# A change to a kernel

A Trainium2 kernel in raw Bass. Each change is traced through the code before it is run; then its result is given, and at the end why.

## The inputs

From the reference program:

~~~python
kernel_name = 'mk_xattn_ffn_d1_seqx_r4_3cdfb0'
~~~

The reference program's inputs, by name, type and shape:

~~~text
x: float32 [128, 128, 256]
ctx_1024: float32 [128, 128, 256]
L0_xattn_Wq: float32 [256, 256]
L0_xattn_bq: float32 [256]
L0_xattn_Wk: float32 [256, 256]
L0_xattn_bk: float32 [256]
L0_xattn_Wv: float32 [256, 256]
L0_xattn_bv: float32 [256]
L0_xattn_Wo: float32 [256, 256]
L0_xattn_bo: float32 [256]
L0_ffn_W1: float32 [256, 128]
L0_ffn_b1: float32 [128]
L0_ffn_W2: float32 [128, 8]
L0_ffn_b2: float32 [8]
L0_ffn_expert_W: float32 [8, 256, 256]
L0_ffn_expert_b: float32 [8, 256]
~~~

## The kernel

This version passes the check below. Parts that the changes do not touch are left out, as marked.

~~~python
import concourse.bass as bass
from concourse import mybir
from contextlib import ExitStack
F32 = mybir.dt.float32
BF16 = mybir.dt.bfloat16
U32 = mybir.dt.uint32
I32 = mybir.dt.int32
ALU = mybir.AluOpType
ACT = mybir.ActivationFunctionType
AX = mybir.AxisListType
GT = 4
def build(nc, x, xT, ctx, wq, bq, wk, bk, wv, bv, wo, bo, w1, b1, w2, b2, we, be, out):
    TILES, P, D = x.shape
    KC = D // P
    E = we.shape[0]
    FF = w1.shape[1]
    C = 64
    R = 32
    RG = P // R
    HD = R // 2
    PAIRS = D // R
    N = GT * P
# ... lines 23 to 27 left out
    ROW = D + 4
    MEAN, RSTD, TOKEN = D, D + 2, D + 3
# ... lines 30 to 34 left out
    QUAD = 4
    BATCH = 2 * QUAD
    TABLE_STEPS = range(9, STEPS - 1, 2)
# ... lines 38 to 47 stand in the diff
        def sb(name, shape, dt=F32):
            return stack.enter_context(nc.sbuf_tensor(name, shape, dt))
        def banks(name, count):
            return stack.enter_context(nc.psum_tensor(name, [P, count, 512], F32))
        def sem(name):
            return stack.enter_context(nc.semaphore(name))
# ... lines 54 to 59 left out
        tri = sb("tri", [P, P])
        before = sb("before", [P, P], BF16)
        ones = sb("ones", [P, P], BF16)
        causal = sb("causal", [P, 3, C])
        carry = sb("carry", [P, KC * N])
        neg_half = sb("neg_half", [P, 1])
        average = sb("average", [P, P])
        eps_col = sb("eps_col", [P, 1])
        iota_m8 = sb("iota_m8", [P, E])
        expert_base = sb("expert_base", [P, E], BF16)
# ... lines 70 to 73 left out
        bias_q = sb("bias_q", [P, KC])
        bias_k = sb("bias_k", [P, KC])
        bias_v = sb("bias_v", [P, D])
        bias_o = sb("bias_o", [P, D])
        bias_1 = sb("bias_1", [FF, 1])
        bias_2 = sb("bias_2", [P, E])
        bias_e = sb("bias_e", [P, E, D])
        wq_sb = sb("wq_sb", [P, KC, D])
        wk_sb = sb("wk_sb", [P, KC, D])
        wv_sb = sb("wv_sb", [P, KC, D])
        wo_sb = sb("wo_sb", [P, KC, D])
        w1_sb = sb("w1_sb", [P, KC, FF])
        w2_sb = sb("w2_sb", [FF, E])
        we_sb = sb("we_sb", [P, KC, E, D])
        x_in = sb("x_in", [P, 2, GT, D])
        x_res = sb("x_res", [P, 2, GT, D])
        ctxT = sb("ctxT", [P, 2, KC, N])
# ... lines 91 to 95 left out
        x_T = sb("x_T", [P, KC, N])
        ex = sb("ex", [P, KC, N])
        pos = sb("pos", [P, KC, N])
        qp = sb("qp", [P, KC, N])
        kp = sb("kp", [P, 2, KC, N])
        qsel = sb("qsel", [P, 2, KC, 2, N])
        vsel = sb("vsel", [P, 2, GT, PAIRS, 2, R])
# ... lines 103 to 115 left out
        first = sb("first", [P, GT])
# ... lines 117 to 124 left out
        taken_sum = sb("taken_sum", [1, E + 1])
# ... lines 126 to 131 left out
        sc0 = stage[:, 4 * KC * 512:].rearrange("p (t g h s q) -> p t g h s q", t=GT // 2, g=RG, h=KC, s=2)
        rows2 = sb("rows2", [P, RING, ROW])
        x3T = sb("x3T", [P, 2, QUAD, D])
# ... lines 135 to 144 stand in the diff
        s_qsel = [sem("s_qsel0"), sem("s_qsel1")]
        s_bucket = [sem("s_bucket0"), sem("s_bucket1")]
        s_pad = sem("s_pad")
        s_wmean = sem("s_wmean")
        s_wcent = sem("s_wcent")
# ... lines 150 to 152 left out
        s_st1 = sem("s_st1")
# ... lines 154 to 156 left out
        s_xT = sem("s_xT")
        s_scales = sem("s_scales")
        s_scale = sem("s_scale")
        s_xs = sem("s_xs")
        s_q = sem("s_q")
        s_qe = sem("s_qe")
        s_qp = sem("s_qp")
        s_k = sem("s_k")
        s_ke = sem("s_ke")
        s_kp = sem("s_kp")
        s_v = sem("s_v")
        s_vs = sem("s_vs")
# ... lines 169 to 175 left out
        s_sc = sem("s_sc")
# ... lines 177 to 179 left out
        s_o = sem("s_o")
# ... lines 181 to 191 left out
        s_x2T = sem("s_x2T")
        s_h = sem("s_h")
        s_hT = sem("s_hT")
# ... lines 195 to 212 left out
        def product_at(i):
            at = D * (i % 2)
# ... lines 215 to 217 left out
        def n(t, per=1, k=0):
            i, d = t
            return 2 * per * i + per * d + k
        def held(eng, value):
            return value if isinstance(value, int) else eng.to_reg(value)
        def half(t):
            i, d = t
            return i + d // 2
        def slot(t):
            return t[1] % 2
# ... lines 228 to 243 left out
        def load_table(eng_type, table, held_values):
            first = BATCH * table
            for at in range(first, SLOTS if table == TABLES else first + BATCH, QUAD):
                held_values.extend(nc.values_load_multi_w_load_instructions(
                    (row_of if eng_type == mybir.EngineType.SP else expert_of)[0:1, at:at + QUAD], [eng_type],
                    min_val=0, max_val=SPARE if eng_type == mybir.EngineType.SP else E - 1,
# ... lines 250 to 255 stand in the diff
        def of_x_tokens(t):
            return x.rearrange("(i v t) p n -> i v (t p) n", v=2, t=GT)[half(t), slot(t), :, :]\
                .rearrange("(p c) n -> p c n", c=GT)
        def of_xT(t):
            return xT[group_no(t), :, :].rearrange("p (k n) -> p k n", k=KC)
        def of_ctx(t):
            return ctx.rearrange("(i v) p (k n) -> i v p k n", v=2, k=KC)[bass.ds(half(t), 1), slot(t), :, :, :]\
                .rearrange("o p k n -> (o p) k n")
        def quarters(t):
            for g in range(RG):
                for s in range(2):
# ... lines 267 to 285 stand in the diff
                sp.dma_start(bias_e[:, :, :],
                             be.rearrange("(o e) n -> o e n", o=1).to_broadcast((P, E, D))).then_inc(s_eld, 16)
                sp.wait_ge(s_const, POOL_MADE)
                sp.dma_start(buckets[SPARE:SPARE + P, :], pad_row[:, :]).then_inc(s_spare, 16)
            first_rows = []
            def load_slots(slots):
                if slots and slots[0] % BATCH == 0 and slots[0] < BATCH * TABLES:
                    table = table_of(slots[0])
                    routed = TABLE_STEPS[table] - STAGES
                    sp.wait_ge(s_bucket[routed % 2], 16 * GT * (routed // 2 + 1))
                    sp.wait_ge(s_bucket[1 - routed % 2], 16 * GT * ((routed + 1) // 2))
                    sp.wait_ge(s_tab, TAB * table + TAB)
                    load_table(mybir.EngineType.SP, table, first_rows)
                for i in slots:
                    r = i % RING
                    if i >= RING:
# ... lines 302 to 319 stand in the diff
                        sp.wait_ge(s_const, POOL_MADE)
                        sp.wait_ge(s_x1, added)
# ... lines 322 to 340 stand in the diff
            sp.wait_ge(s_spare, 16)
            sp.wait_ge(s_tab, TAB * TABLES + TAB)
# ... lines 343 to 345 left out
            for e in range(E):
                sp.dma_start(buckets[bass.ds(pads[e], P), :], pad_row[:, :]).then_inc(s_pad, 16)
            for s in range(2):
                sp.wait_ge(s_bucket[s], 16 * GT * (NG // 2))
            sp.wait_ge(s_pad, 16 * E)
# ... lines 351 to 354 left out
        def _(pool):
# ... lines 356 to 364 left out
            pool.iota(iota_m8[:, :], pattern=[[1, E]], base=-E, channel_multiplier=0,
                      allow_small_or_imprecise_dtypes=True).then_inc(s_const, 1)
            pool.iota(tokens[:, :], pattern=[[P, TILES]], base=0, channel_multiplier=1).then_inc(s_const, 1)
            pool.iota(pad_at[:, :], pattern=[[CAP, E]], base=0, channel_multiplier=0,
                      allow_small_or_imprecise_dtypes=True).then_inc(s_const, 1)
            pool.iota(slot_no[:, :], pattern=[[1, LAST]], base=0, channel_multiplier=0,
                      allow_small_or_imprecise_dtypes=True).then_inc(s_const, 1)
            pool.memset(taken[:, :], 0.0).then_inc(s_const, 1)
            pool.wait_ge(s_const, 14)
            pool.affine_select(out=ident[:, :], in_=ident[:, :], compare_op=ALU.not_equal, fill=1.0,
                               base=0, pattern=[[-1, P]], channel_multiplier=1).then_inc(s_const, 1)
            pool.affine_select(out=tri[:, :], in_=tri[:, :], compare_op=ALU.is_ge, fill=0.0,
                               base=0, pattern=[[1, P]], channel_multiplier=-1).then_inc(s_const, 1)
# ... lines 378 to 387 stand in the diff
                pool.wait_ge(s_mv2, n(merge, k=1))
                if group_no(merge) >= 1:
                    pool.wait_ge(s_x2n, n(merge, 4))
                    pool.wait_ge(s_rstd2, n(merge))
                pool.tensor_tensor(ve2[:, :], row[:, slot(merge), :, MEAN + 1], column(eps_col),
                                   ALU.add).then_inc(s_ve2, 1)
                pool.wait_ge(s_ve2, n(merge, k=1))
                pool.tensor_tensor(row[:, slot(merge), :, RSTD], ve2[:, :], column(neg_half),
                                   ALU.pow).then_inc(s_rstd2, 1)
                pool.tensor_copy(row[:, slot(merge), :, TOKEN].bitcast(U32),
# ... lines 398 to 411 left out
            def step(j, load, norm, project, attend, merge, route):
# ... lines 413 to 420 left out
                if norm:
                    pool.wait_ge(s_xT, 16 * n(norm, k=1))
                    pool.wait_ge(s_scale, 16 * n(norm, k=1))
                    pool.tensor_tensor(x_T[:, :, :], x_T[:, :, :],
                                       scale[:, :].rearrange("p (o n) -> p o n", o=1).to_broadcast((P, KC, N)),
                                       ALU.mult).then_inc(s_xs, 1)
# ... lines 427 to 431 left out
                if attend:
                    pool.wait_ge(s_zinv, n(attend, k=1))
# ... lines 434 to 439 stand in the diff
                                       ALU.add).then_inc(s_xb, 1)
                if route and j < STEPS - 1:
                    scatter_rows(route)
                if load:
                    pool.wait_ge(s_mv1, n(load, k=1))
                    if group_no(load) >= 1:
                        pool.wait_ge(s_rstd1, n(load))
                    pool.tensor_tensor(ve1[:, :], mv1[:, :, 1], column(eps_col), ALU.add).then_inc(s_ve1, 1)
                    pool.wait_ge(s_ve1, n(load, k=1))
# ... lines 449 to 454 stand in the diff
                scatter(quad)
            for r in range(RING):
# ... lines 457 to 468 stand in the diff
                for pair in range(len(slots) // 2):
                    i = slots[2 * pair]
# ... lines 471 to 473 left out
                    act.activation(x3T[:, i // QUAD % 2, 2 * pair:2 * pair + 2, :],
                                   turned_at(i)[0].rearrange("p (o n) -> p o n", n=D), ACT.Copy).then_inc(s_x3T, 1)
            def step(j, load, norm, project, attend, merge, route):
                if norm:
                    act.wait_ge(s_scales, 16 * n(norm, k=1))
                    if group_no(norm) >= 1:
# ... lines 480 to 491 stand in the diff
                    if group_no(merge) >= 1:
                        act.wait_ge(s_x2Tp, n(merge))
                    for t in range(GT):
                        act.activation(x2n[:, t, :], row[:, slot(merge), t, 0:D], ACT.Identity,
                                       scale=row[:, slot(merge), t, RSTD:RSTD + 1]).then_inc(s_x2n, 1)
                if merge:
                    act.wait_ge(s_x2Tp, n(merge, k=1))
                    if group_no(merge) >= 1:
                        act.wait_ge(s_h, n(merge))
                    act.activation(x2T[:, :, :], b_a[:, :, :], ACT.Copy).then_inc(s_x2T, 1)
                if norm:
                    first_queries(norm, 0)
                if merge:
# ... lines 505 to 510 stand in the diff
                    first_queries(norm, 1)
                if project:
                    act.wait_ge(s_z, n(project, k=1))
                    if group_no(project) >= 1:
                        act.wait_ge(s_att, n(project, 2))
                    act.activation(u[:, :], z[:, :], ACT.Ln).then_inc(s_ln, 1)
                    act.wait_ge(s_ln, n(project, k=1))
                    act.activation(u[:, :], u[:, :], ACT.Exp, scale=-1.0).then_inc(s_zinv, 1)
                if load:
                    act.wait_ge(s_rstd1, n(load, k=1))
                    if group_no(load) >= 2:
                        act.wait_ge(s_scale, 16 * n(load, k=-1))
                    act.dma_start(scales[slot(load), :].rearrange("(p c) -> p c", c=GT), rstd1[:, :])\
# ... lines 524 to 528 left out
        def _(dve):
            dve.memset(one_e[:, :], 1.0).then_inc(s_cst, 1)
            dve.memset(causal[:, :, :], 1.0).then_inc(s_cst, 1)
# ... lines 532 to 556 stand in the diff
                return small.rearrange("p (t o) -> p t o", o=1).to_broadcast((P, GT, E))
            def per_expert(small):
                return small.rearrange("p (o e) -> p o e", o=1).to_broadcast((P, GT, E))
            def masked(dst, mask, t, done):
                dve.tensor_tensor(dst.rearrange("p g h s q -> p g (h s) q"),
# ... lines 562 to 567 stand in the diff
                    dve.wait_ge(s_qsel[1 - slot(norm)], 128 * half((norm[0], norm[1] + 1)))
                dve.wait_ge(s_qe, n(norm, 4, 2 * h + 2))
                dve.scalar_tensor_tensor(qp[:, h, :], ex[:, h, :], 1.0, pos[:, h, :], ALU.min, ALU.add)\
                    .then_inc(s_qp, 1)
# ... lines 572 to 577 left out
            def per_slot(small, slots):
                return small.rearrange("p (o e) -> p o e", o=1).to_broadcast((1, slots, E))
# ... lines 580 to 587 left out
            def fill_table(table, up):
                first = BATCH * table
# ... lines 590 to 642 left out
            def step(j, load, norm, project, attend, merge, route):
# ... lines 644 to 670 left out
                if attend:
                    if group_no(attend) >= 1:
                        dve.wait_ge(s_o, n(attend))
# ... lines 674 to 676 left out
                if merge:
                    if group_no(merge) >= 1:
                        dve.wait_ge(s_mv2, n(merge))
                    dve.wait_ge(s_x1, n(merge, 2, 2))
# ... lines 681 to 710 stand in the diff
                        masked(sc0[:, t, :, :, :, :], 2, t, s_mc)
                add_bias(extra_slots_of(j))
                add_products(extra_slots_of(j))
                if attend:
                    dve.wait_ge(s_zprod, n(attend, k=1))
                    dve.scalar_tensor_tensor(u[:, :], z[:, :], 2.0, u[:, :], ALU.subtract, ALU.mult,
                                             reverse0=True).then_inc(s_u, 1)
                if project:
                    if attend:
                        dve.wait_ge(s_u, n(attend, k=1))
                    dve.wait_ge(s_qp, n(project, 2, 2))
                    dve.tensor_tensor_scan(z[:, :], carry[:, :], qp[:, :, :].rearrange("p k n -> p (k n)"), 0.0,
                                           ALU.mult, ALU.add).then_inc(s_z, 1)
                if 5 <= j < 5 + E // 2:
                    centre(j - 5)
                if load:
                    if group_no(load) >= 1:
                        dve.wait_ge(s_mv1, n(load))
                    dve.wait_ge(s_x[slot(load)], 16 * half(load) + 16)
# ... lines 730 to 735 stand in the diff
                if j in TABLE_STEPS:
                    fill_table(TABLE_STEPS.index(j), False)
                if attend:
                    dve.wait_ge(s_o, n(attend, k=1))
                    if group_no(attend) >= 1:
                        dve.wait_ge(s_y, n(attend, 2))
                    dve.wait_ge(s_u, n(attend, k=1))
                    for b in range(2):
                        dve.tensor_tensor(attT[:, :, :].rearrange("p k (a b n) -> p k a b n", a=2, b=2)[:, :, :, b, :],
                                          b_b[:, b, :].rearrange("p (k a n) -> p k a n", k=KC, a=2),
                                          u[:, :].rearrange("p (k a b n) -> p k a b n", k=KC, a=2, b=2)[:, :, :, b, :],
                                          ALU.mult).then_inc(s_att, 1)
                if merge:
# ... lines 749 to 764 left out
                    if group_no(merge) >= 1:
                        dve.wait_ge(s_hots, n(merge))
                    dve.tensor_tensor(onehot[:, :, :], per_expert(iota_m8[:, :]), per_tile(first[:, :]), ALU.is_equal)\
# ... lines 768 to 771 left out
            def skewed(block_of_heads):
                flat = block_of_heads.rearrange("p a s r -> p (a s r)")
                return bass.AP(tensor=flat.tensor, offset=flat.offset,
# ... lines 775 to 781 stand in the diff
                for t in range(GT):
                    last = dve.bn_aggr(mv1[:, t, :], st1[:, t, :])
                last.then_inc(s_mv1, 1)
            def aggregate2(merge):
                stats = held(dve, n(merge, 4, 4))
                dve.wait_ge(s_cst, MADE)
                dve.wait_ge(s_st2, stats)
                for t in range(GT):
                    last = dve.bn_aggr(row[:, slot(merge), t, MEAN:MEAN + 2], st2[:, t, :])
                last.then_inc(s_mv2, 1)
            schedule(step)
            for at, quad in enumerate(TAIL):
                add_bias(quad)
                if at:
                    add_products(TAIL[at - 1])
# ... lines 797 to 811 stand in the diff
                for t in range(GT):
                    for k in range(KC):
                        last = pe.transpose(dst[:, k, P * t:P * t + P], src[:, t, P * k:P * k + P], ident[:, :])
                return last
            def channels_first(dst, w, rows, h):
                for k in range(KC):
                    last = pe.matmul(dst, w[:, k, P * h:P * h + P], rows[:, k, :], start=(k == 0), stop=(k == KC - 1))
                return last
            def tokens_first(dst, lhsT, w, t):
# ... lines 821 to 826 stand in the diff
                for h in range(KC):
                    for g in range(RG):
                        last = pe.matmul(b_s[:, g, 256 * t + 128 * h:256 * t + 128 * h + 128],
                                         kp[strip(g), a, h, at:at + P], qsel[strip(g), a, h, :, at + C:at + P],
                                         start=True, stop=True)
                return last
            def early_scores(attend, pair):
                a = slot(attend)
                for h in range(KC):
                    for odd in range(2):
                        for g in range(RG):
                            at = P * (2 * pair + odd)
                            last = pe.matmul(b_s[C * odd:C * odd + C, g, 256 * pair + 128 * h:256 * pair + 128 * h + 128],
# ... lines 840 to 850 left out
            def early_sums(attend, pair):
                d = slot(attend)
                for h in range(KC):
                    for s in range(2):
                        for g in range(RG):
                            for odd in range(2):
                                last = pe.matmul(
# ... lines 858 to 861 left out
            def logit_products():
                for t in range(GT):
                    last = pe.matmul(b_s[:, 0, E * t:E * t + E], hT[:, P * t:P * t + P], w2_sb[:, :],
# ... lines 865 to 872 left out
            def turn(slots):
                for i in slots:
                    r = i % RING
                    pe.wait_ge(s_rows2[r], 16 * (i // RING) + 16)
                    into, at = turned_at(i)
                    for k in range(KC):
                        last = pe.transpose(into[:, at + P * k:at + P * k + P], rows2[:, r, P * k:P * k + P], ident[:, :])
                    if i % 2:
                        last.then_inc(s_x3Tp, 1)
            def multiply(slots):
                for i in slots:
# ... lines 884 to 890 left out
                    for k in range(KC):
                        last = pe.matmul(product_at(i), x3T[:, i // QUAD % 2, i % QUAD, P * k:P * k + P],
# ... lines 893 to 895 left out
            def ranks(last_group):
# ... lines 897 to 901 left out
                for t in range(GT - 1):
                    pe.matmul(b_a[:, 1, E * (t + 1):GT * E], ones[:, :],
                              onehot[:, t:t + 1, :].to_broadcast((P, GT - 1 - t, E)), start=False, stop=False)
                for t in range(GT):
                    pe.matmul(out_of, ones[:, :], onehots[:, t:t + 1, :].to_broadcast((P, GT, E)),
# ... lines 907 to 909 left out
                    counted += [onehot[:, t, :] for t in range(GT)]
                for at, hot in enumerate(counted):
# ... lines 912 to 955 stand in the diff
                if extra_slots_of(j):
                    pe.wait_ge(s_place, n(route, k=1))
# ... lines 958 to 960 left out
                if merge:
                    pe.wait_ge(s_x2n, n(merge, 4, 4))
                    if project:
                        pe.wait_ge(s_ke, n(project, 4, 4))
                    turned(b_a, x2n).then_inc(s_x2Tp, 1)
                if attend:
                    if project:
                        pe.wait_ge(s_vs, n(project, 2, 2))
                    elif merge:
                        pe.wait_ge(s_x1, n(merge, 2, 2))
                    if extra_slots_of(j):
# ... lines 972 to 984 stand in the diff
                if merge:
                    pe.wait_ge(s_x2T, n(merge, k=1))
# ... lines 987 to 993 stand in the diff
                    expert_means(j - 5)
                if slots_of(j):
                    if not attend:
                        pe.wait_ge(s_mc, 2 * NG)
# ... lines 998 to 1007 stand in the diff
                multiply(slots_of(j)[2:4])
                if merge:
                    pe.wait_ge(s_hT, n(merge, k=1))
# ... lines 1011 to 1015 left out
                if attend:
                    for b in range(2):
                        pe.wait_ge(s_att, n(attend, 2, 1 + b))
                        for t in range(b, GT, 2):
                            last = tokens_first(b_b[:, b, D * (t // 2):D * (t // 2) + D], attT, wo_sb, t)
# ... lines 1021 to 1065 left out
~~~

## The check

Each version is built for the chip and then run in the instruction-level simulator with its race detector on. The run must end, and the outputs must be finite and agree with the reference within bounds. A version can fail by a data race, a semaphore race, a deadlock, NaN or inf, wrong values, a read of memory that it has not written, or a refusal by the build. The simulator fills memory that was never written with NaN and refuses most reads of bytes that still belong to an earlier tile.

## Change 1, to the kernel above

~~~diff
--- before.py
+++ after.py
@@ -38,10 +38,15 @@
     TABLES = len(TABLE_STEPS)
     LAST = SLOTS - BATCH * TABLES
     CAP_BLOCKS = CAP // P
-    WEIGHTS = 16 * 14
+    KEY_WEIGHTS = 16 * 3
+    VALUE_WEIGHTS = 16 * 2
+    QUERY_WEIGHTS = 16 * 3
+    WEIGHTS = 16 * 6
     EXPERTS = 16 * (E + 1)
-    POOL_MADE = 22
-    MADE = 13
+    POOL_MADE = 18
+    ZEROED = 2
+    MADE = 11
+    AHEAD = 2
     ROUND = 1.5 * (1 << 23)
     TAB = 13
     with ExitStack() as stack:
@@ -135,10 +140,15 @@
         b_s = banks("b_s", RG)
         b_a = banks("b_a", 2)
         b_b = banks("b_b", 2)
+        s_wk = sem("s_wk")
+        s_wv = sem("s_wv")
+        s_wq = sem("s_wq")
         s_wld = sem("s_wld")
         s_eld = sem("s_eld")
         s_const = sem("s_const")
         s_cst = sem("s_cst")
+        s_qzero = sem("s_qzero")
+        s_vzero = sem("s_vzero")
         s_x = [sem("s_xin0"), sem("s_xin1")]
         s_xr = [sem("s_xr0"), sem("s_xr1")]
         s_ctx = [sem("s_ctx0"), sem("s_ctx1")]
@@ -250,6 +260,10 @@
                     skip_runtime_bounds_check_because="the tables are computed on the chip within these bounds")[1])
         def group_no(t):
             return 2 * t[0] + t[1] if isinstance(t[0], int) else NG
+        def in_place(project):
+            return project if project and group_no(project) >= AHEAD else None
+        def ahead(norm):
+            return norm if norm and group_no(norm) < AHEAD else None
         def of_x(t):
             return x.rearrange("(i v t) p n -> i v p t n", v=2, t=GT)[bass.ds(half(t), 1), slot(t), :, :, :]\
                 .rearrange("o p t n -> (o p) t n")
@@ -267,19 +281,21 @@
                     yield slice(R * g + HD * s, R * g + HD * (s + 1)), s
         @block.sync
         def _(sp):
-            def load_weights():
-                for dst, w in ((wq_sb, wq), (wk_sb, wk), (wv_sb, wv), (wo_sb, wo)):
-                    sp.dma_start(dst[:, :, :], w.rearrange("(k p) n -> p k n", p=P)).then_inc(s_wld, 16)
-                sp.dma_start(w1_sb[:, :, :], w1.rearrange("(k p) n -> p k n", p=P)).then_inc(s_wld, 16)
+            def load_rows(load):
+                sp.dma_start(x_in[:, slot(load), :, :], of_x_tokens(load)).then_inc(s_x[slot(load)], 16)
+            def load_context(norm):
+                sp.dma_start(ctxT[:, slot(norm), :, :], of_ctx(norm)).then_inc(s_ctx[slot(norm)], 16)
+            def load_first(first, second):
+                load_context(first)
+                sp.dma_start(wv_sb[:, :, :], wv.rearrange("(k p) n -> p k n", p=P)).then_inc(s_wv, 16)
+                sp.dma_start(x_T[:, :, :], of_xT(first)).then_inc(s_xT, 16)
+                load_rows(second)
+                load_context(second)
+                sp.dma_start(wo_sb[:, :, :], wo.rearrange("(k p) n -> p k n", p=P)).then_inc(s_wld, 16)
                 sp.dma_start(w2_sb[:, :], w2).then_inc(s_wld, 16)
-                for dst, b in ((bias_q, bq), (bias_k, bk)):
-                    for k in range(KC):
-                        sp.dma_start(dst[:, k:k + 1],
-                                     b[P * k:P * k + P].rearrange("(p o) -> p o", o=1)).then_inc(s_wld, 16)
-                for dst, b, wide in ((bias_v, bv, D), (bias_o, bo, D), (bias_2, b2, E)):
+                for dst, b, wide in ((bias_o, bo, D), (bias_2, b2, E)):
                     sp.dma_start(dst[:, :],
                                  b.rearrange("(o n) -> o n", o=1).to_broadcast((P, wide))).then_inc(s_wld, 16)
-                sp.dma_start(bias_1[:, :], b1.rearrange("(n o) -> n o", o=1)).then_inc(s_wld, 16)
             def load_experts():
                 for e in range(E):
                     sp.dma_start(we_sb[:, :, e, :], we[e, :, :].rearrange("(k p) n -> p k n", p=P)).then_inc(s_eld, 16)
@@ -302,18 +318,15 @@
                         sp.wait_ge(s_outs[r], 16 * (i // RING))
                     sp.dma_start(rows2[:, r, :], buckets[bass.ds(first_rows.pop(0), P), :]).then_inc(s_rows2[r], 16)
             def step(j, load, norm, project, attend, merge, route):
-                if load:
-                    if group_no(load) >= 2:
-                        sp.wait_ge(s_st1, n(load, 4, -4))
-                    sp.dma_start(x_in[:, slot(load), :, :], of_x_tokens(load)).then_inc(s_x[slot(load)], 16)
-                    if group_no(load) == 0:
-                        load_weights()
-                if norm:
-                    if group_no(norm) >= 2:
-                        sp.wait_ge(s_v, n(norm, 2, -2))
-                    sp.dma_start(ctxT[:, slot(norm), :, :], of_ctx(norm)).then_inc(s_ctx[slot(norm)], 16)
-                    if group_no(norm) == 1:
-                        load_experts()
+                if load and group_no(load) == 0:
+                    load_rows(load)
+                    load_first(load, (0, 1))
+                if load and group_no(load) >= 2:
+                    sp.wait_ge(s_st1, n(load, 4, -4))
+                    load_rows(load)
+                if norm and group_no(norm) >= AHEAD:
+                    sp.wait_ge(s_v, n(norm, 2, -2))
+                    load_context(norm)
                 if attend:
                     if group_no(attend) >= 2:
                         added = held(sp, n(attend, 2, -2))
@@ -322,19 +335,22 @@
                     sp.dma_start(x_res[:, slot(attend), :, :], of_x(attend)).then_inc(s_xr[slot(attend)], 16)
                 for quad in (extra_slots_of(j), slots_of(j)):
                     load_slots(quad)
-                if load:
-                    if group_no(load) >= 1:
-                        sp.wait_ge(s_q, n(load, 2))
+                if load and group_no(load) >= 1:
+                    sp.wait_ge(s_q, n(load, 2))
                     sp.dma_start(x_T[:, :, :], of_xT(load)).then_inc(s_xT, 16)
                 if norm:
                     free = held(sp, n(norm, k=-1))
                     made = held(sp, n(norm, 2, 2))
                     if group_no(norm) >= 2:
                         sp.wait_ge(s_sc, free)
+                    else:
+                        sp.wait_ge(s_qzero, group_no(norm) + 1)
                     sp.wait_ge(s_qp, made)
                     for rows, s in quarters(norm):
                         sp.dma_start(qsel[rows, slot(norm), :, s, :], qp[rows, :, :])\
                             .then_inc(s_qsel[slot(norm)], 16)
+                if norm and group_no(norm) == AHEAD:
+                    load_experts()
             schedule(step)
             for quad in TAIL[:1]:
                 load_slots(quad)
@@ -378,10 +394,7 @@
             pool.affine_select(out=before[:, :], in_=before[:, :], compare_op=ALU.is_gt, fill=0.0,
                                base=0, pattern=[[1, P]], channel_multiplier=-1).then_inc(s_const, 1)
             pool.memset(pad_row[:, TOKEN:TOKEN + 1].bitcast(U32), NOBODY).then_inc(s_const, 1)
-            for v in range(2):
-                pool.memset(qsel[:, v, :, :, :], 0.0).then_inc(s_const, 1)
-                pool.memset(vsel[:, v, :, :, :, :], 0.0).then_inc(s_const, 1)
-            pool.wait_ge(s_wld, WEIGHTS)
+            pool.memset(qsel[:, 0, :, :, :], 0.0).then_inc(s_qzero, 1)
             def column(col):
                 return col[:, :].to_broadcast((P, GT))
             def scale2(merge):
@@ -434,6 +447,8 @@
                     pool.tensor_tensor(z[:, :], z[:, :], u[:, :], ALU.mult).then_inc(s_zprod, 1)
                     for quad in (extra_slots_of(j - 1), slots_of(j - 1)):
                         scatter(quad)
+                    if group_no(attend) == 0:
+                        pool.wait_ge(s_wld, WEIGHTS)
                     pool.wait_ge(s_xr[slot(attend)], 16 * half(attend) + 16)
                     pool.tensor_tensor(x_res[:, slot(attend), :, :], x_res[:, slot(attend), :, :],
                                        bias_o[:, :].rearrange("p (o n) -> p o n", o=1).to_broadcast((P, GT, D)),
@@ -449,6 +464,8 @@
                     if group_no(load) >= 1:
                         pool.wait_ge(s_scales, 16 * n(load))
                     pool.tensor_tensor(rstd1[:, :], ve1[:, :], column(neg_half), ALU.pow).then_inc(s_rstd1, 1)
+                    if group_no(load) == 0:
+                        pool.memset(qsel[:, 1, :, :, :], 0.0).then_inc(s_qzero, 1)
             schedule(step)
             scatter(slots_of(STEPS - 1))
             for quad in TAIL:
@@ -457,12 +474,31 @@
                 pool.wait_ge(s_outs[r], 16 * ((SLOTS - r + RING - 1) // RING))
         @block.scalar
         def _(act):
+            act.dma_start(wk_sb[:, :, :], wk.rearrange("(k p) n -> p k n", p=P)).then_inc(s_wk, 16)
+            for k in range(KC):
+                act.dma_start(bias_k[:, k:k + 1],
+                              bk[P * k:P * k + P].rearrange("(p o) -> p o", o=1)).then_inc(s_wk, 16)
+            act.dma_start(wq_sb[:, :, :], wq.rearrange("(k p) n -> p k n", p=P)).then_inc(s_wq, 16)
             act.preload_act_table_set("natural_log_exp_and_others")
-            act.wait_ge(s_wld, WEIGHTS)
+            act.dma_start(bias_v[:, :], bv.rearrange("(o n) -> o n", o=1).to_broadcast((P, D))).then_inc(s_wv, 16)
+            for k in range(KC):
+                act.dma_start(bias_q[:, k:k + 1],
+                              bq[P * k:P * k + P].rearrange("(p o) -> p o", o=1)).then_inc(s_wq, 16)
+            act.dma_start(w1_sb[:, :, :], w1.rearrange("(k p) n -> p k n", p=P)).then_inc(s_wld, 16)
+            act.dma_start(bias_1[:, :], b1.rearrange("(n o) -> n o", o=1)).then_inc(s_wld, 16)
+            def keys(group, h, queries_before):
+                if group_no(group) == 0:
+                    act.wait_ge(s_wk, KEY_WEIGHTS)
+                act.wait_ge(s_k, n(group, 2, h + 1))
+                if queries_before:
+                    act.wait_ge(s_qp, queries_before)
+                act.activation(ex[:, h, :], b_a[:, h, :], ACT.Exp, bias=bias_k[:, h:h + 1]).then_inc(s_ke, 1)
+                act.activation(pos[:, h, :], b_a[:, h, :], ACT.Relu, bias=bias_k[:, h:h + 1]).then_inc(s_ke, 1)
             def first_queries(norm, h):
+                if group_no(norm) == 0:
+                    act.wait_ge(s_wq, QUERY_WEIGHTS)
                 act.wait_ge(s_q, n(norm, 2, h + 1))
-                if group_no(norm) >= 1:
-                    act.wait_ge(s_kp, n(norm, 2, h - 1))
+                act.wait_ge(s_kp, n(norm, 2, h + 1 if ahead(norm) else h - 1))
                 act.activation(ex[:, h, :], b_a[:, h, :], ACT.Exp, bias=bias_q[:, h:h + 1]).then_inc(s_qe, 1)
                 act.activation(pos[:, h, :], b_a[:, h, :], ACT.Relu, bias=bias_q[:, h:h + 1]).then_inc(s_qe, 1)
             def turn_out(slots):
@@ -480,12 +516,12 @@
                         act.wait_ge(s_xs, n(norm))
                     act.dma_start(scale[:, :], scales[slot(norm):slot(norm) + 1, :].to_broadcast((P, N)))\
                         .then_inc(s_scale, 16)
-                if project:
+                if ahead(norm):
                     for h in range(KC):
-                        act.wait_ge(s_k, n(project, 2, h + 1))
-                        act.wait_ge(s_qp, n(project, 2, h + 1))
-                        act.activation(ex[:, h, :], b_a[:, h, :], ACT.Exp, bias=bias_k[:, h:h + 1]).then_inc(s_ke, 1)
-                        act.activation(pos[:, h, :], b_a[:, h, :], ACT.Relu, bias=bias_k[:, h:h + 1]).then_inc(s_ke, 1)
+                        keys(norm, h, n(norm, 2, h - 1) if group_no(norm) else 0)
+                if in_place(project):
+                    for h in range(KC):
+                        keys(project, h, n(project, 2, h + 1))
                 turn_out(extra_slots_of(j))
                 if merge:
                     act.wait_ge(s_rstd2, n(merge, k=1))
@@ -505,6 +541,8 @@
                     act.wait_ge(s_h, n(merge, k=1))
                     if group_no(merge) >= 1:
                         act.wait_ge(s_lg, n(merge))
+                    if group_no(merge) == 0:
+                        act.wait_ge(s_wld, WEIGHTS)
                     act.activation(hT[:, :], b_a[0:FF, 1, :], ACT.Relu, bias=bias_1[:, :]).then_inc(s_hT, 1)
                 turn_out(slots_of(j))
                 if norm:
@@ -532,25 +570,28 @@
             dve.memset(carry[:, :], 1.0).then_inc(s_cst, 1)
             dve.wait_ge(s_cst, 3)
             dve.memset(carry[:, :].rearrange("p (t n) -> p t n", n=P)[:, :, 0:1], 0.0).then_inc(s_cst, 1)
-            dve.wait_ge(s_const, POOL_MADE)
-            dve.tensor_copy(causal[C:P, 0, :], tri[C:P, C:P]).then_inc(s_cst, 1)
-            dve.tensor_copy(causal[0:C, 1, :], tri[0:C, 0:C]).then_inc(s_cst, 1)
-            dve.tensor_copy(causal[0:C, 2, :], tri[0:C, 0:C]).then_inc(s_cst, 1)
-            dve.tensor_copy(causal[C:P, 2, :], tri[C:P, C:P]).then_inc(s_cst, 1)
-            for at, step_by in ((0, 2.0 * P), (P // 2, 2.0)):
-                dve.tensor_scalar(expert_base[at:at + P // 2, :], iota_m8[at:at + P // 2, :], float(E), step_by,
-                                  ALU.add, ALU.mult).then_inc(s_cst, 1)
-            dve.memset(taken_sum[:, :], 0.0).then_inc(s_cst, 1)
-            dve.wait_ge(s_wld, WEIGHTS)
-            dve.wait_ge(s_wmean, 1)
-            dve.tensor_tensor(wq_sb[:, :, :], wq_sb[:, :, :],
-                              b_s[:, 0, 0:D].rearrange("p (o n) -> p o n", o=1).to_broadcast((P, KC, D)),
-                              ALU.subtract).then_inc(s_cst, 1)
-            dve.wait_ge(s_wmean, 2)
-            dve.tensor_tensor(w1_sb[:, :, :], w1_sb[:, :, :],
-                              b_s[:, 1, 0:FF].rearrange("p (o n) -> p o n", o=1).to_broadcast((P, KC, FF)),
-                              ALU.subtract).then_inc(s_cst, 1)
-            dve.wait_ge(s_cst, MADE)
+            dve.memset(vsel[:, 0, :, :, :, :], 0.0).then_inc(s_vzero, 1)
+            def constants():
+                dve.wait_ge(s_const, POOL_MADE)
+                dve.tensor_copy(causal[C:P, 0, :], tri[C:P, C:P]).then_inc(s_cst, 1)
+                dve.tensor_copy(causal[0:C, 1, :], tri[0:C, 0:C]).then_inc(s_cst, 1)
+                dve.tensor_copy(causal[0:C, 2, :], tri[0:C, 0:C]).then_inc(s_cst, 1)
+                dve.tensor_copy(causal[C:P, 2, :], tri[C:P, C:P]).then_inc(s_cst, 1)
+                for at, step_by in ((0, 2.0 * P), (P // 2, 2.0)):
+                    dve.tensor_scalar(expert_base[at:at + P // 2, :], iota_m8[at:at + P // 2, :], float(E), step_by,
+                                      ALU.add, ALU.mult).then_inc(s_cst, 1)
+                dve.memset(taken_sum[:, :], 0.0).then_inc(s_cst, 1)
+                dve.memset(vsel[:, 1, :, :, :, :], 0.0).then_inc(s_vzero, 1)
+            def centre_queries():
+                dve.wait_ge(s_wmean, 1)
+                dve.tensor_tensor(wq_sb[:, :, :], wq_sb[:, :, :],
+                                  b_s[:, 0, 0:D].rearrange("p (o n) -> p o n", o=1).to_broadcast((P, KC, D)),
+                                  ALU.subtract).then_inc(s_wcent, 1)
+            def centre_router():
+                dve.wait_ge(s_wmean, 2)
+                dve.tensor_tensor(w1_sb[:, :, :], w1_sb[:, :, :],
+                                  b_s[:, 1, 0:FF].rearrange("p (o n) -> p o n", o=1).to_broadcast((P, KC, FF)),
+                                  ALU.subtract).then_inc(s_wcent, 1)
             def of_mask(which):
                 return causal[:, which, :].rearrange("p (o q) -> p o q", o=1)
             def per_tile(small):
@@ -562,6 +603,27 @@
                                   b_s[:, :, 256 * t:256 * t + 256].rearrange("p g (a q) -> p g a q", q=C),
                                   causal[:, mask, :].rearrange("p (o a q) -> p o a q", o=1, a=1)
                                   .to_broadcast((P, RG, 2 * KC, C)), ALU.mult).then_inc(done, 1)
+            def keys(group, h):
+                dve.wait_ge(s_ke, n(group, 4, 2 * h + 2))
+                if h == 0 and group_no(group) >= 2:
+                    dve.wait_ge(s_sc, n(group, k=-1))
+                dve.scalar_tensor_tensor(kp[:, slot(group), h, :], ex[:, h, :], 1.0, pos[:, h, :],
+                                         ALU.min, ALU.add).then_inc(s_kp, 1)
+            def values(group):
+                if group_no(group) == 0:
+                    dve.wait_ge(s_wv, VALUE_WEIGHTS)
+                if group_no(group) < 2:
+                    dve.wait_ge(s_vzero, group_no(group) + 1)
+                for b in range(2):
+                    dve.wait_ge(s_v, n(group, 2, b + 1))
+                    if b == 0 and group_no(group) >= 2:
+                        dve.wait_ge(s_o, n(group, k=-1))
+                    for t in range(2):
+                        last = dve.tensor_tensor(
+                            skewed(vsel[:, slot(group), 2 * b + t, :, :, :]),
+                            b_b[:, b, D * t:D * t + D].rearrange("p (a s c) -> p a s c", s=2, c=HD),
+                            bias_v[:, :].rearrange("p (a s c) -> p a s c", s=2, c=HD), ALU.add)
+                    last.then_inc(s_vs, 1)
             def queries(norm, h):
                 if h == 0 and group_no(norm) >= 1:
                     dve.wait_ge(s_z, n(norm))
@@ -681,30 +743,23 @@
                     for t in range(GT):
                         dve.bn_stats(st2[:, t, :], row[:, slot(merge), t, 0:D]).then_inc(s_st2, 1)
                     aggregate2(merge)
-                if project:
-                    dve.wait_ge(s_ke, n(project, 4, 2))
-                    if group_no(project) >= 2:
-                        dve.wait_ge(s_sc, n(project, k=-1))
-                    dve.scalar_tensor_tensor(kp[:, slot(project), 0, :], ex[:, 0, :], 1.0, pos[:, 0, :],
-                                             ALU.min, ALU.add).then_inc(s_kp, 1)
+                if in_place(project):
+                    keys(project, 0)
                 if attend:
                     dve.wait_ge(s_sb, n(attend, k=1))
                     for t in range(2):
                         masked(sc1[:, 2 + t, :, :, :, :], t, t, s_mb)
-                if project:
-                    dve.wait_ge(s_ke, n(project, 4, 4))
-                    dve.scalar_tensor_tensor(kp[:, slot(project), 1, :], ex[:, 1, :], 1.0, pos[:, 1, :],
-                                             ALU.min, ALU.add).then_inc(s_kp, 1)
-                    for b in range(2):
-                        dve.wait_ge(s_v, n(project, 2, b + 1))
-                        if b == 0 and group_no(project) >= 2:
-                            dve.wait_ge(s_o, n(project, k=-1))
-                        for t in range(2):
-                            last = dve.tensor_tensor(
-                                skewed(vsel[:, slot(project), 2 * b + t, :, :, :]),
-                                b_b[:, b, D * t:D * t + D].rearrange("p (a s c) -> p a s c", s=2, c=HD),
-                                bias_v[:, :].rearrange("p (a s c) -> p a s c", s=2, c=HD), ALU.add)
-                        last.then_inc(s_vs, 1)
+                if in_place(project):
+                    keys(project, 1)
+                    values(project)
+                if ahead(norm):
+                    keys(norm, 0)
+                    if group_no(norm) == 0:
+                        centre_queries()
+                    keys(norm, 1)
+                    values(norm)
+                if ahead(norm) and group_no(norm) == 1:
+                    centre_router()
                 if attend:
                     dve.wait_ge(s_sc, n(attend, k=1))
                     for t in range(2):
@@ -730,6 +785,8 @@
                     for t in range(GT):
                         dve.bn_stats(st1[:, t, :], x_in[:, slot(load), t, :]).then_inc(s_st1, 1)
                     aggregate1(load)
+                    if group_no(load) == 0:
+                        constants()
                 if norm:
                     queries(norm, 0)
                 add_bias(slots_of(j))
@@ -775,7 +832,6 @@
                                ap=[list(flat.ap[0]), [2 * R, PAIRS], [R + HD, 2], [1, HD]])
             def aggregate1(load):
                 stats, used = held(dve, n(load, 4, 4)), held(dve, n(load))
-                dve.wait_ge(s_cst, MADE)
                 dve.wait_ge(s_st1, stats)
                 if group_no(load) >= 1:
                     dve.wait_ge(s_ve1, used)
@@ -797,15 +853,10 @@
             add_products(TAIL[-1])
         @block.tensor
         def _(pe):
-            pe.wait_ge(s_const, POOL_MADE)
-            pe.wait_ge(s_wld, WEIGHTS)
-            for k in range(KC):
-                last = pe.matmul(b_s[:, 0, 0:D], average[:, :], wq_sb[:, k, :], start=(k == 0), stop=(k == KC - 1))
-            last.then_inc(s_wmean, 1)
-            for k in range(KC):
-                last = pe.matmul(b_s[:, 1, 0:FF], average[:, :], w1_sb[:, k, :], start=(k == 0), stop=(k == KC - 1))
-            last.then_inc(s_wmean, 1)
-            pe.wait_ge(s_cst, MADE)
+            def column_means(dst, w):
+                for k in range(KC):
+                    last = pe.matmul(dst, average[:, :], w[:, k, :], start=(k == 0), stop=(k == KC - 1))
+                last.then_inc(s_wmean, 1)
             def strip(g):
                 return slice(R * g, R * g + R)
             def turned(dst, src):
@@ -821,6 +872,17 @@
                 for k in range(KC):
                     last = pe.matmul(dst, lhsT[:, k, P * t:P * t + P], w[:, k, :], start=(k == 0), stop=(k == KC - 1))
                 return last
+            def keys(group, h):
+                a = slot(group)
+                if h == 0:
+                    pe.wait_ge(s_ctx[a], 16 * half(group) + 16)
+                channels_first(b_a[:, h, :], wk_sb, ctxT[:, a, :, :], h).then_inc(s_k, 1)
+            def values(group):
+                a = slot(group)
+                for t in range(GT):
+                    last = tokens_first(b_b[:, t // 2, D * (t % 2):D * (t % 2) + D], ctxT[:, a, :, :], wv_sb, t)
+                    if t % 2:
+                        last.then_inc(s_v, 1)
             def late_scores(attend, first, t):
                 a = slot(attend)
                 at = P * (first + t)
@@ -912,44 +974,75 @@
                     last = pe.matmul(b_a[:, 1, GT * E:GT * E + E], ones[:, :], hot, start=(at == 0),
                                      stop=(at == len(counted) - 1))
                 return last
+            def queries_product(norm, h, merge, project):
+                if h == 0:
+                    pe.wait_ge(s_xs, n(norm, k=1))
+                    if group_no(norm) == 0:
+                        pe.wait_ge(s_wcent, 1)
+                    if merge:
+                        pe.wait_ge(s_x2T, n(merge, k=1))
+                    elif ahead(norm):
+                        pe.wait_ge(s_ke, n(norm, 4, 4))
+                    else:
+                        pe.wait_ge(s_qe, n(norm, 4))
+                        pe.wait_ge(s_ke, n(project, 4, 4))
+                elif merge:
+                    pe.wait_ge(s_hT, n(merge, k=1))
+                channels_first(b_a[:, h, :], wq_sb, x_T, h).then_inc(s_q, 1)
             def step(j, load, norm, project, attend, merge, route):
                 if attend:
-                    keys = held(pe, n(attend, 2, 2))
+                    made_keys = held(pe, n(attend, 2, 2))
                     if slots_of(j - 1):
                         pe.wait_ge(s_sums, slots_of(j - 1)[-1] + 1)
                     if 5 <= j - 1 < 5 + E // 2:
                         pe.wait_ge(s_centred, j - 5)
-                    pe.wait_ge(s_const, POOL_MADE)
-                    pe.wait_ge(s_kp, keys)
+                    pe.wait_ge(s_kp, made_keys)
+                    if group_no(attend) == 0:
+                        pe.wait_ge(s_wcent, 2)
                     pe.wait_ge(s_qsel[slot(attend)], 128 * half(attend) + 128)
                     late_scores(attend, 0, 0)
                     late_scores(attend, 0, 1).then_inc(s_sa, 1)
-                if project:
-                    a = slot(project)
-                    pe.wait_ge(s_ctx[a], 16 * half(project) + 16)
+                if ahead(norm):
+                    if group_no(norm) == 0:
+                        pe.wait_ge(s_wk, KEY_WEIGHTS)
+                    else:
+                        pe.wait_ge(s_qe, n(norm, 4))
+                    keys(norm, 0)
+                    keys(norm, 1)
+                    if group_no(norm) == 0:
+                        pe.wait_ge(s_const, POOL_MADE)
+                        pe.wait_ge(s_wq, QUERY_WEIGHTS)
+                        column_means(b_s[:, 0, 0:D], wq_sb)
+                        pe.wait_ge(s_wv, VALUE_WEIGHTS)
+                    else:
+                        pe.wait_ge(s_vs, n(norm, 2))
+                    values(norm)
+                    if group_no(norm) == 1:
+                        pe.wait_ge(s_wld, WEIGHTS)
+                        column_means(b_s[:, 1, 0:FF], w1_sb)
+                if in_place(project):
                     pe.wait_ge(s_qe, n(project, 4, 4))
-                    channels_first(b_a[:, 0, :], wk_sb, ctxT[:, a, :, :], 0).then_inc(s_k, 1)
+                    keys(project, 0)
                     if route:
                         pe.wait_ge(s_place, n(route, k=1))
-                    channels_first(b_a[:, 1, :], wk_sb, ctxT[:, a, :, :], 1).then_inc(s_k, 1)
+                    keys(project, 1)
                 elif route:
                     pe.wait_ge(s_place, n(route, k=1))
+                if norm and attend and not in_place(project):
+                    queries_product(norm, 0, merge, project)
                 if attend:
                     masked = held(pe, n(attend, 2, 2))
-                    pe.wait_ge(s_const, POOL_MADE)
                     pe.wait_ge(s_ma, masked)
                     late_scores(attend, 2, 0)
                     late_scores(attend, 2, 1).then_inc(s_sb, 1)
-                if project:
+                if in_place(project):
                     if merge:
                         pe.wait_ge(s_x1, n(merge, 2, 2))
-                    for t in range(GT):
-                        last = tokens_first(b_b[:, t // 2, D * (t % 2):D * (t % 2) + D], ctxT[:, a, :, :], wv_sb, t)
-                        if t % 2:
-                            last.then_inc(s_v, 1)
+                    values(project)
+                if norm and attend and not in_place(project):
+                    queries_product(norm, 1, merge, project)
                 if attend:
                     masked = held(pe, n(attend, 2, 2))
-                    pe.wait_ge(s_const, POOL_MADE)
                     pe.wait_ge(s_mb, masked)
                     early_scores(attend, 0)
                     early_scores(attend, 1).then_inc(s_sc, 1)
@@ -972,13 +1065,8 @@
                         pe.wait_ge(s_sums, extra_slots_of(j)[-1] + 1)
                     for t in range(2):
                         late_sums(attend, t)
-                if norm:
-                    pe.wait_ge(s_xs, n(norm, k=1))
-                    if merge:
-                        pe.wait_ge(s_x2T, n(merge, k=1))
-                    elif project:
-                        pe.wait_ge(s_ke, n(project, 4, 4))
-                    channels_first(b_a[:, 0, :], wq_sb, x_T, 0).then_inc(s_q, 1)
+                if norm and (in_place(project) or not attend):
+                    queries_product(norm, 0, merge, project)
                 if attend:
                     for t in range(2, GT):
                         late_sums(attend, t)
@@ -987,7 +1075,6 @@
                     channels_first(b_a[0:FF, 1, :], w1_sb, x2T, 0).then_inc(s_h, 1)
                 if attend:
                     masked = held(pe, n(attend, 2, 2))
-                    pe.wait_ge(s_const, POOL_MADE)
                     pe.wait_ge(s_mc, masked)
                 if 5 <= j < 5 + E // 2:
                     pe.wait_ge(s_eld, EXPERTS)
@@ -998,10 +1085,8 @@
                     turn(slots_of(j))
                 if attend:
                     early_sums(attend, 0)
-                if norm:
-                    if merge:
-                        pe.wait_ge(s_hT, n(merge, k=1))
-                    channels_first(b_a[:, 1, :], wq_sb, x_T, 1).then_inc(s_q, 1)
+                if norm and (in_place(project) or not attend):
+                    queries_product(norm, 1, merge, project)
                 multiply(slots_of(j)[0:2])
                 if attend:
                     early_sums(attend, 1).then_inc(s_o, 1)
~~~

### Trace

1. Hunks in order.
- Constants: WEIGHTS splits into KEY 48, VALUE 32, QUERY 48, WEIGHTS 96; POOL_MADE 22 to 18; MADE 13 to 11; AHEAD = 2.
- Semaphores: s_wk, s_wv, s_wq, s_qzero, s_vzero are new. Helpers `in_place` and `ahead` are new.
- sync: `load_first` carries ctxT, wv, x_T, x_in slot 1, wo, w2, bias_o, bias_2; x_T, qsel and expert loads are re-conditioned.
- pool: qsel memsets count on s_qzero; the s_wld wait moves to the first attend.
- scalar: issues wk, wq, w1 and biases; `keys` is added; `first_queries` gets new waits on ex and pos.
- vector: vsel memsets, `constants`, two centrings on s_wcent, `keys`, `values`; the MADE wait leaves `aggregate1`.
- tensor: prologue removed; `column_means` (b_s), `keys` (b_a), `values` (b_b), `queries_product` (b_a) added, some of them earlier in the step.

2. Counts, with KC = 2. s_wk gets wk and two bias_k columns, 48. s_wv gets wv and bias_v, 32. s_wq gets wq and two bias_q, 48. s_wld gets wo, w2, bias_o, bias_2, w1, bias_1, 96. Two queues feed s_wld, but every wait takes the full total. The pool reaches 14, then three selects and the pad_row memset give 18. Vector: 3 + 1 + 4 + 2 + 1 = 11. All constants match.

3. Stages. The x_T load for `load` waits `s_q >= n(load, 2)`, the previous group's queries, so norm is one step behind load. The old scalar keys waited on `s_qp` for project before that step's queries, so project is one behind norm. Attend needs zinv of a group whose Ln runs at the end of the project step, so it is one later. Thus step 1 has norm 0; step 2 has load 2, norm 1, project 0; step 3 has load 3, norm 2, project 1, attend 0.

4. Do x_T, x_in and ctxT survive the early loads? x_T group 0 counts 16 in `load_first`; group 1 waits s_q 2. x_in slot 0 for group 2 waits s_st1 at n(load,4,-4) = 4. ctxT slot 0 for group 2 waits s_v 2, which is both of group 0's value increments. These buffers are closed.

5. Zeroing. Group 0's qsel DMAs wait s_qzero 1, group 1's wait 2; later groups wait s_sc. `values` waits s_vzero 1 or 2, and the second vsel memset sits in `constants` in step 0, before group 1's values. Closed. The queries' centred weights are covered by `s_wcent >= 1` on the tensor queue. Late scores into b_s wait `s_wcent >= 2`, after both readers of the means.

6. Can step 1 stick? Tensor: keys(0), means of wq after POOL_MADE 18 and s_wq 48, then values after s_wv 32. Vector: keys(0,0), centre_queries after s_wmean 1, keys(0,1), values. Scalar keys(0) has queries_before 0. Queries wait s_xs 1, s_wcent 1, s_ke 4. No edge points back, so the step drains.

7. Step 2, group 1. Tensor waits s_qe 4, then overwrites b_a. Scalar keys wait s_k 3 and 4, and `queries_before` = n(norm,2,h-1) = 1, 2, so group 0's vector reads of ex[h] are finished. `first_queries` then waits s_kp 3, 4. Values wait s_vs 2. The buffers ex, b_a and b_b are ordered here.

8. Step 3, group 2: who orders the reuse of ex? Vector's last reader of ex[:, 0] is `queries(norm, 0)` for group 1, in step 2: `dve.scalar_tensor_tensor(qp[:, h, :], ex[:, h, :], 1.0, pos[:, h, :]...)`, counting s_qp to 3. The next writer is scalar's `first_queries` for group 2: `act.activation(ex[:, h, :], b_a[:, h, :], ACT.Exp, ...)`. Its waits are s_q n(norm,2,1) = 5 and, since ahead(norm) is None, s_kp n(norm,2,-1) = 3.

9. Does s_kp 3 imply that read? Group 1's kp is now made in step 2 by `keys(norm, 0)`, above the load block and above `queries(norm, 0)`. It was formerly made in step 3, from scalar keys that waited `s_qp, n(project, 2, h + 1)`. For project 1 `in_place` is None, so scalar issues no such wait in step 3. s_kp 3 proves nothing about s_qp 3.

10. Does s_q 5 imply it? Tensor in step 3 waits s_kp 2, s_wcent 2, s_qsel[0] 128 (group 0), then runs late scores and `queries_product(norm, 0, ...)`: s_xs 3, s_qe 8, s_ke 8. s_qe 8 is scalar's own write of group 1's queries, not vector's read. s_wcent 2 comes before the queries in vector's step 2. The wait on s_ma, which would follow vector's step 2, stands after this product.

11. Does s_xs 3 carry it? It needs s_xT 48 and s_scale 48. The x_T load for group 2 waits s_q 4 only, and stands in sync's step 2 before the `s_qp, made` wait. The scale comes from rstd1 of load 2, from mv1, which vector issues before `queries(norm, 0)`. Pool's left-out lines before its norm block are not shown, but no printed edge passes through s_qp there.

12. Scalar's remaining waits include, at the end of step 2, s_z 1 for project 0. The scan is above the load block in vector's step, so before group 1's queries. s_rstd1 3 likewise. No printed chain leads from the s_qp 3 increment to scalar's write of ex[:, 0] or pos[:, 0]. Separate engines give no order; the Trainium skill's architecture page states that engines run in parallel and synchronise only through semaphores.

13. The h = 1 half closes: its tensor product follows `s_ma, masked`, which vector issues in step 3, after both query instructions of step 2. From group 3 on, in-place keys wait s_qp again. So only group 2, half 0, is open.

14. Forecast: no deadlock or count fault appears. The fault met first is an unordered write-after-read on ex[:, 0] and pos[:, 0] between vector's group 1 queries and scalar's group 2 queries, which a race detector should report. Left-out lines could still hide an edge, for example in pool's queue.

Verdict before the run: it fails with a data race (chance of passing: 14 in 100).

### Result

The version failed with a data race.

~~~text
RaceCondition: Single-core race (core 0)
WRITE(ex) without proper synchronization with prior op READ(ex) which is DVE instruction #55, but this WRITE is only synchronized with DVE instructions through #54.
Prior Instruction I-5122 : DVE TensorScalarPtr wait:S[s_qe]>=6 out=[dt.float32@qp_set:[[1024, 128], [1, 512]]] in=[dt.float32@ex_set:[[1024, 128], [1, 512]], 1, dt.float32@pos_set:[[1024, 128], [1, 512]]] op0=AluOpType.min reverse0=False op1=AluOpType.add reverse1=False apply_transpose=False is_tensor_scalar_addr=False is_scalar_tensor_tensor=True is_tensor_tensor_scan=False negate_second_output=False  update:S[s_qp]++1
Current Instruction I-3646 : ACT Activation wait:S[s_kp]>=3 out=[dt.float32@ex_set:[[1024, 128], [1, 512]]] in=[dt.float32@b_a_set:[[1024, 128], [1, 512]], dt.float32@bias_q_set:[[2, 128], [1, 1]], 1, 0] func=ActivationFunctionType.Exp  update:S[s_qe]++1
~~~

## Trying a fix

Step 8 found this. The prior READ of `ex` (DVE #55, `s_qe`>=6) is group 1's half-0 query; the current ACT write, `s_kp`>=3, is group 2's. Order reaches only #54. Before its first write, group 2 needs `s_qp` 3; half 1 gets 4.

~~~diff
--- before.py
+++ after.py
@@ -500,4 +500,6 @@
                 act.wait_ge(s_q, n(norm, 2, h + 1))
                 act.wait_ge(s_kp, n(norm, 2, h + 1 if ahead(norm) else h - 1))
+                if group_no(norm) == AHEAD:
+                    act.wait_ge(s_qp, n(norm, 2, h - 1))
                 act.activation(ex[:, h, :], b_a[:, h, :], ACT.Exp, bias=bias_q[:, h:h + 1]).then_inc(s_qe, 1)
                 act.activation(pos[:, h, :], b_a[:, h, :], ACT.Relu, bias=bias_q[:, h:h + 1]).then_inc(s_qe, 1)
~~~

For group 2 the waits are `s_qp` 3 and 4, exactly the vector reads of group 1's two halves, and they precede the writes of both `ex` and `pos`. Those reads need only scalar's step 2 queries and earlier work, so no cycle appears. Later groups are covered by the wait in `keys`. The remaining risk is a second fault that the first one hid, likely in left-out lines or the later steps. Chance of passing: 82 in 100.

The patched version passed the check.

The run confirms that the patched version passes the check; it was not run on a chip. The patch cures the fault: group 2's first write of each half now follows the read it endangered. It gives up no part of the change, only an overlap that was never safe. By step 13 half 1 was ordered already, so its wait to 4 likely adds nothing; no run tested it alone.

## Why change 1 failed

The Trainium skill's architecture overview gives the rule: engines run in parallel and are ordered only by semaphores, so a wait keeps a write behind a read only if the awaited increment is ordered after that read, in the reader's queue or through a chain of waits.

Before the change, ScalarE's keys for group 1 waited for `s_qp`, `n(project, 2, h + 1)`, in the same step as group 2's queries. VectorE made `kp` from those keys, so the later count of `s_kp` carried the read with it.

With no edge, a chip could overwrite `ex` before it is read, giving wrong queries for group 1; whether the timing does so is not run.

The trace in hindsight. Steps 8 to 12 decided it, and they hold: `s_kp` 3 is counted before group 1's query read, and no printed edge passes through `s_qp` 3. Recounted: `n(norm,2,-1)` for group 2 is 3, and the other waits are `s_q` 5, `s_xs` 3, `s_qe` 8 and `s_ke` 8; the weight totals are 48, 32, 48 and 96. Steps 11 and 14 left the pool's unprinted lines open; the message settles that they give no edge. Step 13's closing of the h = 1 half is not tested: the message names only h = 0, and the patched version waits on `s_qp` there too, beside the `s_kp` wait that it keeps. The findings that there is no deadlock and no count fault are supported by the patched version's pass.

To carry over. When work on a shared scratch buffer moves to another step, recheck every wait that used its semaphore as a stand-in for another reader: find whether the awaited increment is still ordered after that read, in the reader's own queue or through a chain of waits.
